# A change to a kernel

A Trainium2 kernel in raw Bass. Each change is traced through the code before it is run; then its result is given, and at the end why.

## The inputs

From the reference program:

~~~python
kernel_name = 'mk_seq_postln_d1_jaxref_r8_3568e0'
~~~

The reference program's inputs, by name, type and shape:

~~~text
L0_attn_x: float32 [2, 1024, 128]
L0_attn_Wq: float32 [128, 128]
L0_attn_bq: float32 [128]
L0_attn_Wk: float32 [128, 128]
L0_attn_bk: float32 [128]
L0_attn_Wv: float32 [128, 128]
L0_attn_bv: float32 [128]
L0_attn_Wo: float32 [128, 128]
L0_attn_bo: float32 [128]
L0_attn_Wpk: float32 [128, 128]
L0_attn_bpk: float32 [128]
L0_attn_Wpq: float32 [128, 128]
L0_attn_bpq: float32 [128]
L0_attn_rel_emb: float32 [128, 128]
L0_ffn_W1: float32 [8, 128, 256]
L0_ffn_b1: float32 [8, 256]
L0_ffn_W3: float32 [8, 128, 256]
L0_ffn_b3: float32 [8, 256]
L0_ffn_W2: float32 [8, 256, 128]
L0_ffn_b2: float32 [8, 128]
L0_ffn_Wg: float32 [128, 8]
L0_ffn_bg: float32 [8]
L0_ffn_Wf: float32 [128, 128]
L0_ffn_bf: float32 [128]
~~~

## The kernel

This version passes the check below. Parts that the changes do not touch are left out, as marked.

~~~python
import concourse.bass as bass
from concourse import mybir
from contextlib import ExitStack
F32 = mybir.dt.float32
BF16 = mybir.dt.bfloat16
F32R = mybir.dt.float32r
ALU = mybir.AluOpType
ACT = mybir.ActivationFunctionType
AX_X = mybir.AxisListType.X
B, T, D = 2, 1024, 128
H, DK = 16, 8
P = 128
NT = T // P
UNITS = B * H
S = 128
# ... lines 16 to 18 left out
QH = 512
SCALE = 1.0 / 24.0 ** 0.5
LOW = -3.0e38
NE, HID = 8, 256
# ... lines 23 to 56 left out
def prologue(nc, a, scr, keep):
    ctx = ExitStack()
    with ctx:
        def sb(name, shape, dt=F32):
            return ctx.enter_context(nc.sbuf_tensor(name, shape, dt))
        def sem(name):
            return ctx.enter_context(nc.semaphore(name))
# ... lines 64 to 85 left out
        ps = [ctx.enter_context(nc.psum_tensor(f"pp{i}", [P, QH], F32)) for i in range(8)]
# ... lines 87 to 134 left out
        def _(pool):
# ... lines 136 to 163 left out
            for half, bound in ((0, HALF), (1, HALF + S)):
                m = keep["pmask"][half * HALF:(half + 1) * HALF, :]
                nc.gpsimd.affine_select(out=m, in_=m, compare_op=ALU.is_ge, fill=0.0,
                                        base=bound - 1 - half * HALF, pattern=[[-1, S]],
                                        channel_multiplier=-1).then_inc(masks, 1)
                pool.wait_ge(masks, 10 + half)
# ... lines 170 to 194 left out
        def _(pe):
            pe.wait_ge(ident_ready, 1)
            step = 0
            def bank():
                if step >= 8:
                    pe.wait_ge(copied, step - 7)
                return ps[step % 8]
# ... lines 202 to 218 left out
            def project(bb):
                nonlocal step
                for which in range(2):
                    for g in (2 * bb, 2 * bb + 1):
                        o = bank()
                        nc.tensor.matmul(o[:], wT[:, which, :], xT[:, g * QH:(g + 1) * QH], start=True, stop=True)\
# ... lines 225 to 235 left out
            for g in range(2):
                o = bank()
                for bb in range(B):
                    for which in range(2):
                        r0 = 4 * H * bb + 2 * H * which
                        last = nc.tensor.matmul(o[r0:r0 + 2 * H, :], ends[:, which, :],
                                                qk[:, which, bb * T + g * QH:bb * T + (g + 1) * QH],
# ... lines 243 to 258 left out
        def _(act):
            copies = [0]
            def evacuate(step):
                act.wait_ge(pe_bank, step + 1)
                o = ps[step % 8]
                if step < 4:
                    nc.scalar.activation(xT[:, step * QH:(step + 1) * QH], o[:], ACT.Copy).then_inc(copied, 1)
# ... lines 266 to 275 left out
                elif step < FAR_AT:
                    bb, i = (0, step - QK0) if step < POS else (1, step - QK1)
                    which, g = i // 2, 2 * bb + i % 2
                    nc.scalar.activation(qk[:, which, g * QH:(g + 1) * QH], o[:], ACT.Identity,
                                         bias=bias[:, which:which + 1]).then_inc(copied, 1)
                else:
                    g = step - FAR_AT
                    nc.scalar.activation(far[:, g * QH:(g + 1) * QH], o[:], ACT.Copy).then_inc(copied, 1)
# ... lines 284 to 315 left out
        def _(v):
# ... lines 317 to 321 left out
            def rest_parts(src, rem, out, done):
                step(nc.vector.tensor_tensor(rem, src, out[0], ALU.subtract))
                step(nc.vector.tensor_copy(out[1], rem))
                nc.vector.tensor_tensor(out[2], rem, out[1], ALU.subtract).then_inc(done, 1)
            def rest_of(c):
# ... lines 327 to 329 left out
                nc.vector.tensor_tensor(rest[:, c % 3, :], chunk_src(*CHUNKS[c]), chunk_part(*CHUNKS[c], 0),
                                        ALU.subtract).then_inc(rest_done, 1)
            def third(c):
                v.wait_ge(rest_done, c + 1)
                v.wait_ge(second_part, c + 1)
                nc.vector.tensor_tensor(chunk_part(*CHUNKS[c], 2), rest[:, c % 3, :], chunk_part(*CHUNKS[c], 1),
                                        ALU.subtract).then_inc(split, 1)
# ... lines 337 to 345 left out
            nc.vector.tensor_scalar(posrel[:, 0:S], pos[:, 0, :], pos[:, 0, 0:1], None, ALU.subtract)
            nc.vector.tensor_scalar(posrel[:, S:S + 1], pos[:, 1, 1:2], pos[:, 1, 0:1], None, ALU.subtract)
            step(nc.vector.tensor_scalar(posrel[:, S + 1:2 * S], pos[:, 1, 1:S], pos[:, 1, 0:1], None, ALU.subtract))
            for which, col, at in ((0, 0, 0), (0, S - 1, H), (1, 0, 0), (1, 1, H)):
                last = nc.vector.tensor_scalar(ends[:, which, at:at + H], hmask[:], pos[:, which, col:col + 1],
                                               None, ALU.mult)
# ... lines 352 to 363 left out
            for g in range(4):
                v.wait_ge(pe_bank, V_AT + g + 1)
                nc.vector.tensor_tensor(keep["v"][:, 4 * g:4 * g + 4, :],
                                        ps[(V_AT + g) % 8][:].rearrange("p (t d) -> p t d", d=D),
                                        bv_row[:].unsqueeze(1).to_broadcast([P, 4, D]), ALU.add).then_inc(v_done, 1)
def inverse_root(nc, step, work, var, out, done, part):
# ... lines 370 to 372 left out
    if part == 0:
        step(nc.vector.tensor_scalar(t1, var, EPS, None, ALU.add))
        step(nc.vector.tensor_scalar(t2.bitcast(I32), t1.bitcast(I32), 1, None, ALU.arith_shift_right))
        step(nc.vector.tensor_scalar(y.bitcast(I32), t2.bitcast(I32), -1, 0x5f3759df, ALU.mult, ALU.add))
    if part > 0:
        step(nc.vector.tensor_tensor(t2, y, y, ALU.mult))
        step(nc.vector.scalar_tensor_tensor(out=t2, in0=t2, scalar=-0.5, in1=t1, op0=ALU.mult, op1=ALU.mult))
        if part < 3:
            step(nc.vector.scalar_tensor_tensor(out=y, in0=t2, scalar=1.5, in1=y, op0=ALU.add, op1=ALU.mult))
        else:
            nc.vector.scalar_tensor_tensor(out=out, in0=t2, scalar=1.5, in1=y, op0=ALU.add, op1=ALU.mult).then_inc(done, 1)
def gate_part(nc, step, t, b, part, done):
    tiles = slice(b * NT, (b + 1) * NT)
# ... lines 386 to 389 left out
    if part == 0:
        step(nc.vector.tensor_reduce(gmax, logit, AX_X, ALU.max))
        nc.vector.tensor_tensor(logit, logit, gmax.unsqueeze(2).to_broadcast([P, NT, NE]), ALU.subtract).then_inc(done, 1)
    if part == 1:
        step(nc.vector.tensor_reduce(gmax, gate, AX_X, ALU.add))
        step(nc.vector.reciprocal(gmax, gmax))
        step(nc.vector.tensor_tensor(gate, gate, gmax.unsqueeze(2).to_broadcast([P, NT, NE]), ALU.mult))
# ... lines 397 to 400 left out
    if part == 4:
        lat = t["later"][:].rearrange("p e f -> p (e f)").unsqueeze(1).to_broadcast([P, NT, NE * NE])
        step(nc.vector.tensor_tensor(fl(t["ties"]), fl(t["ties"]), lat, ALU.mult))
    if part == 5:
        step(nc.vector.tensor_tensor(fl(t["beats"]), fl(t["beats"]), fl(t["ties"]), ALU.add))
    if part == 6:
        step(nc.vector.tensor_reduce(t["rank"][:], t["beats"][:], AX_X, ALU.add))
    if part == 7:
        rank = t["rank"][:]
        step(nc.vector.tensor_scalar(rank, rank, 1.5, None, ALU.is_lt))
        nc.vector.tensor_tensor(t["gwx"][:, b].rearrange("p e t -> p t e"), gate, rank, ALU.mult).then_inc(done, 1)
# ... lines 412 to 419 left out
def attention(nc, a, scr, keep):
    ctx = ExitStack()
    with ctx:
        def sb(name, shape, dt=F32):
            return ctx.enter_context(nc.sbuf_tensor(name, shape, dt))
        def sem(name):
            return ctx.enter_context(nc.semaphore(name))
# ... lines 427 to 445 left out
        pvs = [sb(f"pvs{i}", [P, QH]) for i in range(2)]
# ... lines 447 to 450 left out
        tps = [ctx.enter_context(nc.psum_tensor(f"tps{i}", [P, QH], F32)) for i in range(2)]
        pv = ctx.enter_context(nc.psum_tensor("pv", [P, QH], F32))
        misc = ctx.enter_context(nc.psum_tensor("misc", [P, QH], F32))
# ... lines 454 to 473 left out
        def natural_pieces(t):
# ... lines 475 to 477 left out
            for at, c0, c1, side in ((0, lo, edge, 0), (edge - lo, edge, hi, 1), (hi - lo, 0, lo, 0), (hi, hi, T, 1)):
                while c1 > c0:
                    n = min(c1 - c0, QH - at % QH)
                    if pieces and at % QH and pieces[-1][2:] == (c0, side):
# ... lines 482 to 504 left out
        mv, stats, rstd = keep["mv"], keep["stats"], keep["rstd"]
# ... lines 506 to 525 left out
        def _(sp):
# ... lines 527 to 588 left out
            sp.dma_start(keep["wf"][:], a["L0_ffn_Wf"]).then_inc(keep["wf_in"], 16)
        @block.gpsimd
        def _(pool):
# ... lines 592 to 611 left out
            def add_bias(b, done):
                x = keep["xb"][:, b * NT:(b + 1) * NT, :]
                nc.gpsimd.tensor_tensor(x, x, keep["bo_row"][:].unsqueeze(1).to_broadcast([P, NT, D]), ALU.add)\
# ... lines 615 to 620 left out
            for s in slots():
# ... lines 622 to 624 left out
                if NORM_AT <= s < NORM_AT + 2:
                    g = s - NORM_AT
                    pool.wait_ge(b0_inv, 1)
                    for i in range(4 * g, 4 * g + 4):
                        nc.gpsimd.tensor_scalar(keep["xb"][:, i, :], keep["xb"][:, i, :], mv[:, i, 0:1], rstd[:, i:i + 1],
                                                ALU.subtract, ALU.mult).then_inc(b0_norm, 1)
                if LOW_AT <= s < LOW_AT + 2:
                    g = s - LOW_AT
                    tiles = slice(4 * g, 4 * g + 4)
                    pool.wait_ge(p_done, len(PROJ_AT))
                    pool.wait_ge(p_copied, 4)
                    nc.gpsimd.tensor_tensor(x_lo[:, tiles, :], keep["ctx"][:, tiles, :], x_hi[:, tiles, :], ALU.subtract)\
                        .then_inc(keep["lo0_done"], 1)
                if s == BIAS_AT:
# ... lines 639 to 641 left out
                    nc.gpsimd.tensor_tensor(x, x, keep["bf"][:].unsqueeze(1).to_broadcast([P, NT, D]), ALU.add)\
                        .then_inc(keep["x1_bf0"], 1)
                if not unit(u):
                    if unit(s):
                        set_v(s)
                    if s == UNITS:
# ... lines 648 to 651 left out
                        for n, (w, hi, lo) in enumerate(((w3, w3_hi, w3_lo), (w1, w1_hi, w1_lo))):
                            pool.wait_ge(keep["w_hi_done"], n + 1)
                            nc.gpsimd.tensor_tensor(lo, w, hi, ALU.subtract).then_inc(keep["w_lo_done"], 1)
                    continue
                r = raw[u % 2]
                for kind in range(2):
# ... lines 658 to 665 left out
                    for t in range(NT):
                        last = nc.gpsimd.tensor_scalar(fix[:, t, :], mask[:], r[:, kind, t, col:col + 1], 0.0,
                                                       ALU.mult, ALU.add)
                    last.then_inc(fix_done, 1)
                    pool.wait_ge(fix_done, rel_count(u, kind))
                    nc.gpsimd.tensor_tensor(r[:, kind], r[:, kind], fix[:], ALU.subtract).then_inc(rel_done, 1)
        @block.tensor
        def _(pe):
            def natural(u, t):
# ... lines 675 to 692 left out
                for at, c0, c1, side in natural_pieces(t):
                    nc.tensor.matmul(o[:, at:at + c1 - c0], q[0:M_ROW, t * P:(t + 1) * P], k[0:M_ROW, side, c0:c1],
                                     start=at // QH not in started, stop=False, skip_group_check=True)
                    started.add(at // QH)
                c, x = t * P - lo, HALF + t // 2 * 2 * S + HALF
                nc.tensor.matmul(o[:, c:c + P], pk[:, t % 2, x:x + P], ident[:],
                                 start=False, stop=True, is_transpose=True, skip_group_check=True)
                x = (t + 1) // 2 * 2 * S
                ends = pk[:, (t + 1) % 2, x:x + 2 * HALF]
                if 0 < t < NT - 1:
                    both = o[:, HALF:HALF + 2 * 3 * HALF].rearrange("p (a c) -> p a c", a=2)[:, :, 0:HALF]
                    last = nc.tensor.matmul(both, ends, swap[:],
                                            start=False, stop=True, is_transpose=True, skip_group_check=True)
                else:
                    c = P if t == 0 else 0
                    last = nc.tensor.matmul(o[:, c:c + P], ends, ident[:],
                                            start=False, stop=True, is_transpose=True, skip_group_check=True)
                last.then_inc(nat_done, 1)
            def transposed(u, n):
                kt, half = n // 2, n % 2
# ... lines 713 to 722 left out
                h0, h1 = half * QH, (half + 1) * QH
                first, last = True, None
                n0, n1 = max(h0, (kt - 1) * P), min(h1, (kt + 2) * P)
                for side, c0, c1 in ((1, h0, min(h1, (kt - 1) * P)), (0, max(h0, (kt + 2) * P), h1)):
                    if c1 > c0:
                        last = nc.tensor.matmul(o[:, c0 - h0:c1 - h0], k[0:T_ROWS, side, kt * P:(kt + 1) * P],
                                                q[0:T_ROWS, c0:c1], start=first, stop=False, skip_group_check=True)
                        first = False
                if n1 > n0:
                    for qt, x0 in ((kt - 1, 2 * P), (kt, P), (kt + 1, 0)):
                        c = qt * P
                        if h0 <= c < h1 and 0 <= qt < NT:
                            last = nc.tensor.matmul(o[:, c - h0:c - h0 + P], G[:, qt, x0:x0 + P],
                                                    ident[:], start=first, stop=True,
                                                    is_transpose=True, skip_group_check=True)
                            first = False
                last.then_inc(t_done, 1)
            for s in slots():
                for t in range(NT):
# ... lines 742 to 783 left out
                    if t in RAW_AT and unit(s + 2):
                        u, r = s + 2, RAW_AT[t]
                        kind, half = r // 2, r % 2
# ... lines 787 to 796 left out
                        for i in range(4):
                            tt = 4 * half + i
# ... lines 799 to 826 left out
        def _(act):
            for s in slots():
                for t in range(NT):
# ... lines 830 to 862 left out
                    if t in RAW_AT and unit(s + 2):
                        u, r = s + 2, RAW_AT[t]
                        kind, half = r // 2, r % 2
# ... lines 866 to 869 left out
                        nc.scalar.activation(raw[u % 2][:, kind, 4 * half:4 * half + 4, :].rearrange("p t s -> p (t s)"),
# ... lines 871 to 882 left out
        def _(v):
# ... lines 884 to 886 left out
            for kind, (mask, col) in enumerate(((keep["cmask"], S - 1), (keep["pmask"], 0))):
# ... lines 888 to 891 left out
                for t in range(NT):
                    last = nc.vector.tensor_scalar(tmp[:, t, :], mask[:], r[:, kind, t, col:col + 1], None, ALU.mult)
                last.then_inc(fix_early, 1)
                v.wait_ge(fix_early, kind + 1)
                nc.vector.tensor_tensor(r[:, kind], r[:, kind], tmp, ALU.subtract).then_inc(rel_early, 1)
# ... lines 897 to 906 left out
            def finish(u):
                v.wait_ge(finT_done, u + 1)
                nc.vector.tensor_reduce(csum[:].rearrange("p (h t) n -> p h t n", h=2),
                                        misc[:].rearrange("p (t r h n) -> p h t n r", t=4, r=2, h=2)[:, :, :, 0:DK + 1, :],
                                        AX_X, ALU.add).then_inc(fin_step, 1)
# ... lines 912 to 915 left out
                nc.vector.tensor_tensor(keep["ctx"][:, b * NT:(b + 1) * NT, h * DK:(h + 1) * DK],
                                        csum[:, :, 0:DK], crec[:].unsqueeze(2).to_broadcast([P, NT, DK]),
                                        ALU.mult).then_inc(fin_done, 1)
            for s in slots():
                for t in range(NT):
                    if unit(s):
# ... lines 922 to 931 left out
                        x1 = x0 + hi - lo
                        nc.vector.tensor_tensor_reduce(out=near[u % 2][:, t, x0:x1], in0=nat[t % 2][:, 0:hi - lo],
                                                       in1=skew[u % 2][:, t, x0:x1], scale=1.0, scalar=LOW,
                                                       op0=ALU.add, op1=ALU.max,
# ... lines 936 to 939 left out
                    if s - 1 in PROJ_AT and PROJ_AT[s - 1][0] == "project" and 2 <= t < 6:
# ... lines 941 to 943 left out
                        nc.vector.bn_stats(stats[:, i, :], keep["xb"][:, i, :]).then_inc(b0_stat, 1)
                        if t == 5:
                            v.wait_ge(b0_stat, 4 * g + 4)
                            for i in range(4 * g, 4 * g + 4):
                                last = nc.vector.bn_aggr(mv[:, i, :], stats[:, i, :])
# ... lines 949 to 968 left out
                    if t in SUB_AT and unit(s - 1):
# ... lines 970 to 972 left out
                        for i in SUB_AT[t]:
                            lo, hi = near_cols(i)
                            g = near[u % 2][:, i, lo - (i - 1) * P:hi - (i - 1) * P]
                            nc.vector.tensor_scalar(g, g, m_hat[:, i:i + 1], None, ALU.add).then_inc(sub_done, 1)
                if unit(s):
# ... lines 978 to 985 left out
                    with nc.allow_low_precision(reason="second part of the maximum"):
                        nc.vector.tensor_reduce(mparts[:, 1, :], mx[:], AX_X, ALU.add, negate=True).then_inc(m_done, 1)
# ... lines 988 to 990 left out
                    nc.vector.tensor_reduce(m_hat[:], mparts[:, 0:2, :].rearrange("p a t -> p t a"), AX_X, ALU.add).then_inc(m_hat_done, 1)
                if s in PROJ_AT and PROJ_AT[s][0] == "project":
# ... lines 993 to 996 left out
                    nc.vector.tensor_tensor(x, misc[:], x, ALU.add).then_inc(p_read, 1)
                if s in PROJ_AT and PROJ_AT[s][0] == "gates":
                    v.wait_ge(p_done, len(PROJ_AT))
                    nc.vector.tensor_tensor(keep["logit"][:, 0:NT, :], misc[:, 0:NT * NE].rearrange("p (t e) -> p t e", e=NE),
                                            keep["bg"][:].unsqueeze(1).to_broadcast([P, NT, NE]), ALU.add)\
                        .then_inc(p_read, 1)
def ffn(nc, a, scr, keep, out):
    ctx = ExitStack()
    NTOK = B * NT
    GROUPS = NTOK // 4
    PAIRS = 3
    with ctx:
        def sb(name, shape, dt=F32):
            return ctx.enter_context(nc.sbuf_tensor(name, shape, dt))
        def sem(name):
            return ctx.enter_context(nc.semaphore(name))
# ... lines 1013 to 1015 left out
        w2 = keep["v"][:].rearrange("p (e c) o -> p e c o", c=2)
        w2_hi, w2_lo = (sb(n, [P, NE, 2, D], F32R) for n in ("w2_hi", "w2_lo"))
        b1, b3, wg, bg = (keep[n] for n in ("b1", "b3", "wg", "bg"))
        wf, bf, b2rep = keep["wf"], keep["bf"], keep["b2rep"]
        nmr = sb("nmr", [P, NTOK])
        tile_mask = sb("tile_mask", [NT * NE, NT])
        b2diag = sb("b2diag", [NT * NE, NT, D])
        xT = sb("xT2", [P, NT, P])
        y = keep["raw"][0][:].rearrange("p a t s -> p (a t) s")
        acc = keep["raw"][1][:].rearrange("p a t s -> p (a t s)").rearrange("p (g q) -> p g q", g=GROUPS)
        x1 = keep["xb"]
        stats, mv, rstd, logit, epsc = (keep[n] for n in ("stats", "mv", "rstd", "logit", "epsc"))
        gates = dict((n, keep[n]) for n in ("logit", "gate", "gmax", "rank", "gwx", "later"))
        pairs = keep["ctx"][:, 0:NT, :].rearrange("p t d -> p (t d)").rearrange("p (a t e f) -> p a t e f", a=2, t=NT, e=NE)
        gates["beats"], gates["ties"] = pairs[:, 0], pairs[:, 1]
        gate, gwx = keep["gate"], keep["gwx"]
        gwT = [sb(f"gwT{b}", [NT * NE, P]) for b in range(B)]
        h3b = [sb(f"h3b{i}", [P, QH]) for i in range(2)]
        hg = [sb(f"hg{i}", [P, 2, QH]) for i in range(2)]
        hf = [sb(f"hf{i}", [P, 2, QH]) for i in range(2)]
        h_hi, h_lo = (sb(n, [P, PAIRS, 2, QH], F32R) for n in ("h_hi", "h_lo"))
        gated = [sb(f"gated{i}", [P, QH]) for i in range(2)]
        weight = keep["probs"]
        warm = sb("warm", [P, 1])
        ps = [ctx.enter_context(nc.psum_tensor(f"pf{i}", [P, QH], F32)) for i in range(8)]
        UP = 5
        DOWN, SIDE = (5, 6), 7
        w_gate, b_up = keep["w_gate"], keep["b_up"]
        w2_in = [sem(f"w2_in{i}") for i in range(2)]
        w2_hi_done, w2_lo_done = sem("w2_hi_done"), sem("w2_lo_done")
        b2_in, wf_in, tm = keep["b2_in"], keep["wf_in"], sem("tm")
        ctxT, ctxT_c, proj, yadd = sem("ctxT"), sem("ctxT_c"), sem("proj"), sem("yadd")
        dv, rs, rt, rr, x1_done, x1_bf = (sem(n) for n in ("dv", "rs", "rt", "rr", "x1_done", "x1_bf"))
        st_done, x_lo_rest = sem("st_done"), sem("x_lo_rest")
        x1T, x1T_c, lg, lgc = sem("x1T"), sem("x1T_c"), sem("lg"), sem("lgc")
        glog, gexp, gwd, gwTd, gwTc, bd = (sem(n) for n in ("glog", "gexp", "gwd", "gwTd", "gwTc", "bd"))
        g_out = sem("g_out")
# ... lines 1053 to 1059 stand in the diff
        units = [(g, e, c) for g in range(GROUPS) for e in range(NE) for c in range(2)]
        PER_GROUP = 2 * NE
        LAST = len(units) - 1
        DOWN_LAG = 5
        entries = []
        for g in range(GROUPS):
            for e in (0, 1, 2, 3, 4, NE, 5, 6, 7):
                entries.append((g, e, PER_GROUP * g + (14 if e == NE else 2 * e + DOWN_LAG)))
        ENTRY = {(g, e): k for k, (g, e, _) in enumerate(entries)}
        def freed(k):
            g, e, _ = entries[k]
            at = k - (NE + 1) * g
            if e == NE:
                return added, NE * g + at
            return mixed, NE * g + at + 1 - (at > 5)
        def adds(k):
            return NE * (k // (NE + 1)) + k % (NE + 1)
        def wait_high(eng, n):
            if n // 2 < LAST // 2:
                eng.wait_ge(hid, n // 2 + 1)
            else:
                eng.wait_ge(last_hi, n % 2 + 1)
        def reused(eng, pair):
            if pair >= PAIRS:
                g, e, _ = units[2 * (pair - PAIRS)]
                eng.wait_ge(down, ENTRY[g, e] + 1)
        HALF_G = GROUPS // B
# ... lines 1087 to 1098 left out
        def group(halves, g):
            i = 4 * (g % HALF_G)
            return halves[g // HALF_G][:, i:i + 4, :]
        def tile1(g, i):
            return 4 * (g - HALF_G) + i
        @block.sync
        def _(sp):
            w2v = a["L0_ffn_W2"].rearrange("e (c p) o -> p e c o", p=P)
            for i in range(2):
                part = slice(i * NE // 2, (i + 1) * NE // 2)
                sp.dma_start(w2[:, part], w2v[:, part]).then_inc(w2_in[i], 16)
            def weights(g):
                half = g % HALF_G
                if g >= HALF_G:
                    sp.wait_ge(mixed, NE * (g - HALF_G + 1))
                for e0, e1, done in ((0, 2, g_first[half]), (2, NE, g_rest[half])):
                    src = bass.AP(scr["gates"], ((g // HALF_G) * NE + e0) * NT * P + 4 * half * P,
                                  [[0, P], [NT * P, e1 - e0], [1, QH]])
                    sp.dma_start(weight[:, NE * half + e0:NE * half + e1, :], src).then_inc(done, 16)
            def gates_out(b):
                sp.wait_ge(gwTc, b + 1)
                sp.dma_start(scr["gates"][b], gwT[b][:]).then_inc(g_out, 16)
                sp.wait_ge(g_out, 16 * (b + 1))
            gates_out(0)
            weights(0)
            weights(1)
            gates_out(1)
            weights(2)
            weights(3)
            ov = out.rearrange("b (t p) d -> p (b t) d", p=P)
            for g in range(GROUPS):
                if g < HALF_G:
                    sp.wait_ge(od_act, 4 * g + 4)
                elif g == HALF_G:
                    sp.wait_ge(od_pool, 4)
                else:
                    sp.wait_ge(od_last, 4)
                sp.dma_start(ov[:, 4 * g:4 * g + 4, :], y[:, 4 * g:4 * g + 4, :]).then_inc(stored, 16)
            sp.wait_ge(stored, 16 * GROUPS)
        @block.gpsimd
# ... lines 1139 to 1148 stand in the diff
            pool.wait_ge(b2_in, 16 * NE)
            pool.wait_ge(tm, 1)
# ... lines 1151 to 1157 stand in the diff
                    pool.wait_ge(x1T_c, g - HALF_G + 1)
                    i = tile1(g, 0)
                    nc.gpsimd.tensor_tensor(group(x_lo, g), xT[:, i:i + 4, :], group(x_hi, g), ALU.subtract).then_inc(x_lo_rest, 1)
                if m == BIAS_M:
                    pool.wait_ge(x1T, GROUPS - HALF_G)
                if BIAS_M <= m < BIAS_M + NT:
                    i = NT + m - BIAS_M
                    nc.gpsimd.tensor_tensor(x1[:, i, :], x1[:, i, :], bf[:], ALU.add).then_inc(x1_bf, 1)
            pool.wait_ge(rr2, 1)
            for i in range(NT, NT + 4):
                nc.gpsimd.tensor_scalar(y[:, i, :], y[:, i, :], mv[:, i, 0:1], rstd[:, i:i + 1],
                                        ALU.subtract, ALU.mult).then_inc(od_pool, 1)
        @block.tensor
        def _(pe):
            def transposes(g, src, done):
                for i in range(4):
                    last = nc.tensor.transpose(ps[SIDE][:, i * P:(i + 1) * P], src[:, 4 * g + i, :], ident[:])
                last.then_inc(done, 1)
            def project(g):
                pe.wait_ge(ctxT_c, g - HALF_G + 1)
                for i in range(4):
                    last = nc.tensor.matmul(ps[SIDE][:, i * P:(i + 1) * P], xT[:, tile1(g, i), :], keep["woT"][:],
                                            start=True, stop=True)
                last.then_inc(proj, 1)
            def down_entry(k):
                g, e, _ = entries[k]
                if k >= 2:
                    pe.wait_ge(*freed(k - 2))
                o = ps[DOWN[k % 2]]
                if e == NE:
                    pe.wait_ge(bd, NT)
                    for i in range(4):
                        last = nc.tensor.matmul(o[:, i * P:(i + 1) * P], b2diag[:, 4 * (g % HALF_G) + i, :],
                                                gwT[g // HALF_G][:], start=True, stop=True)
                else:
                    pe.wait_ge(w2_hi_done, e // (NE // 2) + 1)
                    pe.wait_ge(w2_lo_done, e // (NE // 2) + 1)
                    pair = NE * g + e
                    hi, lo = h_hi[:, pair % PAIRS], h_lo[:, pair % PAIRS]
                    for c in range(2):
                        wait_high(pe, 2 * pair + c)
# ... lines 1199 to 1208 stand in the diff
                pe.wait_ge(added, NE * (g + 1))
                pe.wait_ge(wf_in, 16)
                for i in range(4):
                    last = nc.tensor.matmul(ps[bank][:, i * P:(i + 1) * P], acc[:, g, i * P:(i + 1) * P], wf[:],
                                            start=True, stop=True)
                last.then_inc(fin, 1)
            k = 0
            pe.wait_ge(keep["w_hi_done"], 2)
            pe.wait_ge(keep["w_lo_done"], 2)
            pe.wait_ge(keep["lo0_done"], 2)
            for n, (g, e, c) in enumerate(units):
                if n % PER_GROUP == 0 and g >= HALF_G:
                    pe.wait_ge(x1T_c, g - HALF_G + 1)
                    pe.wait_ge(x_lo_rest, g - HALF_G + 1)
                if n in GWT_AT:
                    b = GWT_AT[n]
                    if b == 0:
                        pe.wait_ge(keep["gw0_done"], 1)
                    else:
                        pe.wait_ge(gwd, 1)
                        pe.wait_ge(lgc, 1)
                    nc.tensor.transpose(ps[SIDE][0:NT * NE, 0:P], gwx[:, b].rearrange("p e t -> p (e t)"), ident[:])\
                        .then_inc(gwTd, 1)
                x_h, x_l = group(x_hi, g), group(x_lo, g)
                for j, w_h, w_l in ((2 * n, w3_hi, w3_lo), (2 * n + 1, w1_hi, w1_lo)):
                    if j >= UP:
                        if (j - UP) % 2 == 0:
                            pe.wait_ge(h3c, (j - UP) // 2 + 1)
                        else:
                            pe.wait_ge(hgd, (j - UP) // 2 + 1)
                    o, cols = ps[j % UP], slice(c * P, (c + 1) * P)
                    nc.tensor.matmul(o[:], w_h[:, e, cols], x_h, start=True, stop=False)
                    nc.tensor.matmul(o[:], w_l[:, e, cols], x_h, start=False, stop=False)
                    nc.tensor.matmul(o[:], w_h[:, e, cols], x_l, start=False, stop=True).then_inc(up, 1)
                if n in CONTEXT_AT:
                    g2 = CONTEXT_AT[n]
                    if g2 == HALF_G:
# ... lines 1246 to 1249 left out
                if n in PROJECT_AT:
                    g2 = PROJECT_AT[n]
                    if g2 == HALF_G:
# ... lines 1253 to 1256 left out
                if n in TOKENS_AT:
                    g2 = TOKENS_AT[n]
                    pe.wait_ge(x1_done, 4 * (g2 - HALF_G) + 4)
                    if g2 == HALF_G:
                        pe.wait_ge(yadd, 2)
                    else:
                        pe.wait_ge(x1T_c, 1)
                    transposes(g2, x1, x1T)
                if n == GATES_AT:
                    pe.wait_ge(x1T_c, 2)
                    pe.wait_ge(w_gate, 32)
                    for i in range(NT):
                        last = nc.tensor.matmul(ps[SIDE][:, i * NE:(i + 1) * NE], xT[:, i, :], wg[:], start=True, stop=True)
                    last.then_inc(lg, 1)
                while k < len(entries) and entries[k][2] == n:
                    if entries[k][1] == NE:
                        pe.wait_ge(gwTc, entries[k][0] // HALF_G + 1)
                    down_entry(k)
                    k += 1
                if n in FINAL_AT:
                    g2 = FINAL_AT[n]
                    if g2 == 0:
                        pe.wait_ge(gwTc, 2)
                    else:
                        pe.wait_ge(fy, g2)
# ... lines 1282 to 1288 stand in the diff
                return x.rearrange("p t d -> p (t d)")
            def silu_high(pair):
                act.wait_ge(hgd, 2 * pair + 2)
                reused(act, pair)
                nc.scalar.activation(h_hi[:, pair % PAIRS], hg[pair % 2][:], ACT.Silu).then_inc(hid, 1)
            def silu_full(pair):
                if pair >= 2:
                    act.wait_ge(lod, 2 * (pair - 1))
                nc.scalar.activation(hf[pair % 2][:], hg[pair % 2][:], ACT.Silu).then_inc(hfd, 1)
            def silu_last(c):
                pair = LAST // 2
                act.wait_ge(hgd, 2 * pair + c + 1)
                if c == 0:
                    reused(act, pair)
                nc.scalar.activation(h_hi[:, pair % PAIRS, c, :], hg[pair % 2][:, c, :], ACT.Silu).then_inc(last_hi, 1)
                if c == 0:
                    act.wait_ge(lod, 2 * (pair - 1))
                nc.scalar.activation(hf[pair % 2][:, c, :], hg[pair % 2][:, c, :], ACT.Silu).then_inc(last_f, 1)
            nc.scalar.activation(warm[:], epsc[:], ACT.Silu)
            act.wait_ge(b_up, 32)
            for n, (g, e, c) in enumerate(units):
                if n in GWT_AT:
                    b = GWT_AT[n]
                    act.wait_ge(gwTd, b + 1)
                    nc.scalar.activation(gwT[b][:], ps[SIDE][0:NT * NE, 0:P], ACT.Copy).then_inc(gwTc, 1)
                act.wait_ge(up, 2 * n + 1)
                if n >= 2:
                    act.wait_ge(hgd, n - 1)
                nc.scalar.activation(h3b[n % 2][:], ps[2 * n % UP][:], ACT.Identity, bias=b3[:, e, c:c + 1])\
                    .then_inc(h3c, 1)
                if n in CONTEXT_AT:
                    g2 = CONTEXT_AT[n]
                    act.wait_ge(ctxT, g2 - HALF_G + 1)
                    i = tile1(g2, 0)
                    nc.scalar.activation(flat(xT[:, i:i + 4, :]), ps[SIDE][:], ACT.Copy).then_inc(ctxT_c, 1)
                if n in TOKENS_AT:
                    g2 = TOKENS_AT[n]
                    act.wait_ge(x1T, g2 - HALF_G + 1)
                    i = tile1(g2, 0)
                    nc.scalar.activation(flat(group(x_hi, g2)), ps[SIDE][:], ACT.Copy)
                    nc.scalar.activation(flat(xT[:, i:i + 4, :]), ps[SIDE][:], ACT.Copy).then_inc(x1T_c, 1)
# ... lines 1330 to 1333 left out
                if n == ROOT_AT:
                    act.wait_ge(rs, 2)
                    nc.scalar.activation(rstd[:, NT:NTOK], mv[:, NT:NTOK, 1], ACT.Sqrt, bias=epsc[:]).then_inc(rt, 1)
                if n == NORM_AT:
                    act.wait_ge(rr, 1)
                if NORM_AT <= n < NORM_AT + 4:
                    for i in range(NT + 2 * (n - NORM_AT), NT + 2 * (n - NORM_AT) + 2):
                        nc.scalar.activation(x1[:, i, :], y[:, i, :], ACT.Identity, bias=nmr[:, i:i + 1],
                                             scale=rstd[:, i:i + 1]).then_inc(x1_done, 1)
                if n == GATES_AT + 2:
                    act.wait_ge(glog, 1)
                    nc.scalar.activation(gate[:, NT:NTOK, :], logit[:, NT:NTOK, :], ACT.Exp).then_inc(gexp, 1)
                if n == LAST:
# ... lines 1347 to 1349 left out
            act.wait_ge(rs2, GROUPS - 1)
            i = NTOK - 4
# ... lines 1352 to 1356 left out
            act.wait_ge(rs2, GROUPS)
            nc.scalar.activation(rstd[:, i:NTOK], mv[:, i:NTOK, 1], ACT.Sqrt, bias=epsc[:]).then_inc(rt2, 1)
        @block.vector
        def _(v):
# ... lines 1361 to 1365 left out
            def stats_of(g):
                for i in range(4 * g, 4 * g + 4):
                    nc.vector.bn_stats(stats[:, i, :], y[:, i, :]).then_inc(st_done, 1)
            def means_of(g, count, done):
                v.wait_ge(st_done, count)
                for i in range(4 * g, 4 * g + 4):
                    last = nc.vector.bn_aggr(mv[:, i, :], stats[:, i, :])
                last.then_inc(done, 1)
            def residual(g):
                v.wait_ge(proj, g - HALF_G + 1)
                nc.vector.tensor_tensor(y[:, 4 * g:4 * g + 4, :].rearrange("p t d -> p (t d)"), ps[SIDE][:],
                                        keep["xb"][:, 4 * g:4 * g + 4, :].rearrange("p t d -> p (t d)"),
                                        ALU.add).then_inc(yadd, 1)
            def output(g, bank):
                v.wait_ge(fin, g + 1)
                if g == 0:
                    v.wait_ge(keep["x1_bf0"], 1)
                if g == HALF_G:
                    v.wait_ge(x1_bf, NT)
                nc.vector.tensor_tensor(y[:, 4 * g:4 * g + 4, :].rearrange("p t d -> p (t d)"), ps[bank][:],
                                        x1[:, 4 * g:4 * g + 4, :].rearrange("p t d -> p (t d)"), ALU.add).then_inc(fy, 1)
            def weigh(k):
                g, e, _ = entries[k]
                v.wait_ge(down, k + 1)
                if e == NE:
                    return
                half, use = g % HALF_G, g // HALF_G + 1
                v.wait_ge(g_first[half] if e < 2 else g_rest[half], 16 * use)
                if k >= 2 and adds(k - 2):
                    v.wait_ge(added, adds(k - 2))
                dst = acc[:, g, :] if e == 0 else gated[k % 2][:]
                nc.vector.tensor_tensor(dst, ps[DOWN[k % 2]][:], weight[:, NE * half + e, :], ALU.mult).then_inc(mixed, 1)
            def accumulate(k):
                g, e, _ = entries[k]
                if e == 0:
                    return
                if adds(k - 1) > NE * g:
                    v.wait_ge(added, adds(k - 1))
                if e != NE:
                    v.wait_ge(*freed(k))
                part = ps[DOWN[k % 2]] if e == NE else gated[k % 2]
                nc.vector.tensor_tensor(acc[:, g, :], part[:], acc[:, g, :], ALU.add).then_inc(added, 1)
            def inverses(tiles, done):
                step(nc.vector.reciprocal(rstd[:, tiles], rstd[:, tiles]))
                nc.vector.scalar_tensor_tensor(out=nmr[:, tiles], in0=mv[:, tiles, 0], scalar=-1.0, in1=rstd[:, tiles],
                                               op0=ALU.mult, op1=ALU.mult).then_inc(done, 1)
            nc.vector.tensor_reduce(tile_mask[:], ident[0:NT * NE, 0:NT * NE].rearrange("p (e t) -> p t e", e=NE),
                                    AX_X, ALU.add).then_inc(tm, 1)
            k = added_up = 0
            for n, (g, e, c) in enumerate(units):
                v.wait_ge(h3c, n + 1)
                v.wait_ge(up, 2 * n + 2)
                if n >= 4:
                    v.wait_ge(hid, n // 2 - 1)
                    v.wait_ge(hfd, n // 2 - 1)
                nc.vector.scalar_tensor_tensor(out=hg[n // 2 % 2][:, c, :], in0=ps[(2 * n + 1) % UP][:], scalar=b1[:, e, c:c + 1],
                                               in1=h3b[n % 2][:], op0=ALU.add, op1=ALU.mult).then_inc(hgd, 1)
                if n < 4:
                    half = slice((n % 2) * NE // 2, (n % 2 + 1) * NE // 2)
                    if n < 2:
                        v.wait_ge(w2_in[n], 16)
                        nc.vector.tensor_copy(w2_hi[:, half], w2[:, half]).then_inc(w2_hi_done, 1)
                    else:
                        v.wait_ge(w2_hi_done, n - 1)
                        nc.vector.tensor_tensor(w2_lo[:, half], w2[:, half], w2_hi[:, half], ALU.subtract).then_inc(w2_lo_done, 1)
                if k < len(entries) and entries[k][2] + 1 == n:
                    weigh(k)
                    k += 1
                if added_up < len(entries) and entries[added_up][2] + 2 == n:
                    accumulate(added_up)
                    added_up += 1
                if n in RESIDUAL_AT:
                    residual(RESIDUAL_AT[n])
                if n in STATS_AT:
                    v.wait_ge(yadd, STATS_AT[n] - HALF_G + 1)
                    stats_of(STATS_AT[n])
                if n in MEANS_AT:
                    means_of(MEANS_AT[n], 4 * (MEANS_AT[n] - HALF_G + 1), rs)
                if n == ROOT_AT + 1:
                    v.wait_ge(rt, 1)
                    inverses(slice(NT, NTOK), rr)
                if n == GATES_AT + 1:
                    v.wait_ge(lg, 1)
                    nc.vector.tensor_tensor(logit[:, NT:NTOK, :], ps[SIDE][:, 0:NT * NE].rearrange("p (t e) -> p t e", e=NE),
                                            bg[:].unsqueeze(1).to_broadcast([P, NT, NE]), ALU.add).then_inc(lgc, 1)
                    v.wait_ge(lgc, 1)
                if n in GATE_PARTS:
                    if GATE_PARTS[n] == 1:
                        v.wait_ge(gexp, 1)
                    gate_part(nc, step, gates, 1, GATE_PARTS[n], glog if GATE_PARTS[n] == 0 else gwd)
                if n in OUT_AT:
                    output(OUT_AT[n], SIDE)
                if n in OUT_STATS_AT:
                    v.wait_ge(fy, OUT_STATS_AT[n] + 1)
# ... lines 1460 to 1481 stand in the diff
            step(nc.vector.reciprocal(rstd[:, i:NTOK], rstd[:, i:NTOK]))
            for i in range(NTOK - 4, NTOK):
                nc.vector.tensor_scalar(y[:, i, :], y[:, i, :], mv[:, i, 0:1], rstd[:, i:i + 1],
                                        ALU.subtract, ALU.mult).then_inc(od_last, 1)
NAMES = ["L0_attn_x", "L0_attn_Wq", "L0_attn_bq", "L0_attn_Wk", "L0_attn_bk", "L0_attn_Wv", "L0_attn_bv",
         "L0_attn_Wo", "L0_attn_bo", "L0_attn_Wpk", "L0_attn_bpk", "L0_attn_Wpq", "L0_attn_bpq", "L0_attn_rel_emb",
         "L0_ffn_W1", "L0_ffn_b1", "L0_ffn_W3", "L0_ffn_b3", "L0_ffn_W2", "L0_ffn_b2", "L0_ffn_Wg", "L0_ffn_bg",
         "L0_ffn_Wf", "L0_ffn_bf"]
def build(nc, a, out):
    scr = {
        "qparts": nc.dram_tensor("qparts", [UNITS, 3, DK, T], BF16, kind="Internal"),
        "kparts": nc.dram_tensor("kparts", [UNITS, 3, DK, T], BF16, kind="Internal"),
        "far": nc.dram_tensor("far_rows", [P, 3, T], BF16, kind="Internal"),
        "tab": nc.dram_tensor("pos_parts", [3, P, 2 * S], BF16, kind="Internal"),
        "gates": nc.dram_tensor("gates_by_expert", [B, NT * NE, P], F32, kind="Internal"),
        "ring": nc.dram_tensor("skew_ring", [2, 2, NT * P, 2 * S], F32, kind="Internal"),
    }
    ctx = ExitStack()
    with ctx:
        keep = {}
        for name, shape, dt in (("ident", [P, P], F32), ("swap", [P, P], F32), ("identb", [P, P], BF16), ("cmask", [P, S], F32),
                                ("pmask", [P, S], F32), ("woT", [P, P], F32), ("bo_row", [P, D], F32),
# ... lines 1504 to 1507 left out
        keep["probs"] = ctx.enter_context(nc.sbuf_tensor("probs", [P, 16, QH], F32))
        keep["tab"] = ctx.enter_context(nc.sbuf_tensor("tab", [P, 2, H, S], BF16))
        keep["rawqk"] = ctx.enter_context(nc.sbuf_tensor("rawqk", [P, 4, T], BF16))
        keep["raw"] = [ctx.enter_context(nc.sbuf_tensor(f"raw{i}", [P, 2, NT, S], F32)) for i in range(2)]
# ... lines 1512 to 1515 left out
        NTOK = B * NT
        for name, shape in (("stats", [P, NTOK, 6]), ("mv", [P, NTOK, 2]), ("rstd", [P, NTOK]), ("epsc", [P, 1]),
                            ("logit", [P, NTOK, NE]), ("gate", [P, NTOK, NE]), ("gmax", [P, NTOK]),
                            ("wf", [P, D]), ("bf", [P, D]), ("b2rep", [NT * NE, D]),
# ... lines 1520 to 1552 left out
~~~

## The check

Each version is built for the chip and then run in the instruction-level simulator with its race detector on. The run must end, and the outputs must be finite and agree with the reference within bounds. A version can fail by a data race, a semaphore race, a deadlock, NaN or inf, wrong values, a read of memory that it has not written, or a refusal by the build. The simulator fills memory that was never written with NaN and refuses most reads of bytes that still belong to an earlier tile.

## Change 1, to the kernel above

~~~diff
--- before.py
+++ after.py
@@ -1053,7 +1053,7 @@
         g_first, g_rest = ([sem(f"{n}{i}") for i in range(2)] for n in ("g_first", "g_rest"))
         up, h3c, hgd, hfd = (sem(n) for n in ("up", "h3c", "hgd", "hfd"))
         hid, lod, last_hi, last_f, lo_last = (sem(n) for n in ("hid", "lod", "last_hi", "last_f", "lo_last"))
-        down, mixed, added = sem("down"), sem("mixed"), sem("added")
+        down, mixed, added, last_w = sem("down"), sem("mixed"), sem("added"), sem("last_w")
         fin, fy, rs2, rt2, rr2 = (sem(n) for n in ("fin", "fy", "rs2", "rt2", "rr2"))
         od_act, od_pool, od_last, stored = (sem(n) for n in ("od_act", "od_pool", "od_last", "stored"))
         block = ctx.enter_context(nc.Block())
@@ -1139,10 +1139,7 @@
         def _(pool):
             def low(n):
                 wait_high(pool, n)
-                if n // 2 < LAST // 2:
-                    pool.wait_ge(hfd, n // 2 + 1)
-                else:
-                    pool.wait_ge(last_f, 1)
+                pool.wait_ge(hfd, n // 2 + 1)
                 pair, c = n // 2, n % 2
                 nc.gpsimd.tensor_tensor(h_lo[:, pair % PAIRS, c, :], hf[pair % 2][:, c, :], h_hi[:, pair % PAIRS, c, :],
                                         ALU.subtract).then_inc(lod, 1)
@@ -1151,7 +1148,7 @@
             for i in range(NT):
                 nc.gpsimd.tensor_scalar(b2diag[:, i, :], b2rep[:], tile_mask[:, i:i + 1], 0.0, ALU.mult, ALU.add)\
                     .then_inc(bd, 1)
-            for m in range(LAST):
+            for m in range(LAST - 1):
                 low(m)
                 if m in LOW_M:
                     g = LOW_M[m]
@@ -1199,10 +1196,10 @@
                         nc.tensor.matmul(o[:], w2_hi[:, e, c, :], hi[:, c, :], start=c == 0, stop=False)
                         nc.tensor.matmul(o[:], w2_lo[:, e, c, :], hi[:, c, :], start=False, stop=False)
                     for c in range(2):
-                        if 2 * pair + c < LAST:
+                        if pair < LAST // 2:
                             pe.wait_ge(lod, 2 * pair + c + 1)
                         else:
-                            pe.wait_ge(lo_last, 1)
+                            pe.wait_ge(lo_last, c + 1)
                         last = nc.tensor.matmul(o[:], w2_hi[:, e, c, :], lo[:, c, :], start=False, stop=c == 1)
                 last.then_inc(down, 1)
             def final(g, bank):
@@ -1282,7 +1279,19 @@
                     final(g2, SIDE)
             for rest in range(k, len(entries)):
                 down_entry(rest)
-            final(GROUPS - 1, 1)
+            g = GROUPS - 1
+            pe.wait_ge(added, NE * GROUPS - 1)
+            pe.wait_ge(hgd, LAST)
+            for i in range(4):
+                nc.tensor.matmul(ps[0][:, i * P:(i + 1) * P], acc[:, g, i * P:(i + 1) * P], wf[:],
+                                 start=True, stop=False, skip_group_check=True)
+            last_part = gated[(len(entries) - 1) % 2]
+            for i in range(4):
+                pe.wait_ge(last_w, i // 2 + 1)
+                last = nc.tensor.matmul(ps[0][:, i * P:(i + 1) * P], last_part[:, i * P:(i + 1) * P], wf[:],
+                                        start=False, stop=True, skip_group_check=True)
+                if i % 2 == 1:
+                    last.then_inc(fin, 1)
         @block.scalar
         def _(act):
             def flat(x):
@@ -1460,22 +1469,34 @@
                     stats_of(OUT_STATS_AT[n])
                 if n in OUT_MEANS_AT:
                     means_of(OUT_MEANS_AT[n], NT + 4 * (OUT_MEANS_AT[n] + 1), rs2)
-            for j in range(added_up, len(entries) - 1):
-                if j >= k:
-                    weigh(j)
-                accumulate(j)
-            pair = LAST // 2
-            v.wait_ge(last_hi, 2)
-            v.wait_ge(last_f, 2)
-            nc.vector.tensor_tensor(h_lo[:, pair % PAIRS, 1, :], hf[pair % 2][:, 1, :], h_hi[:, pair % PAIRS, 1, :], ALU.subtract)\
-                .then_inc(lo_last, 1)
+            pair, end = LAST // 2, len(entries)
+            accumulate(end - 4)
+            weigh(end - 3)
+            for c in range(2):
+                v.wait_ge(last_hi, c + 1)
+                v.wait_ge(last_f, c + 1)
+                nc.vector.tensor_tensor(h_lo[:, pair % PAIRS, c, :], hf[pair % 2][:, c, :], h_hi[:, pair % PAIRS, c, :],
+                                        ALU.subtract).then_inc(lo_last, 1)
+            accumulate(end - 3)
+            weigh(end - 2)
+            accumulate(end - 2)
+            v.wait_ge(down, end)
+            v.wait_ge(added, adds(end - 3))
+            for half in range(2):
+                cols = slice(half * QH // 2, (half + 1) * QH // 2)
+                nc.vector.tensor_tensor(gated[(end - 1) % 2][:, cols], ps[DOWN[(end - 1) % 2]][:, cols],
+                                        weight[:, NE * ((GROUPS - 1) % HALF_G) + NE - 1, cols], ALU.mult).then_inc(last_w, 1)
             v.wait_ge(rt2, 1)
             inverses(slice(0, NTOK - 4), rr2)
-            weigh(len(entries) - 1)
-            accumulate(len(entries) - 1)
-            output(GROUPS - 1, 1)
-            v.wait_ge(fy, GROUPS)
-            stats_of(GROUPS - 1)
+            for half in range(2):
+                i = NTOK - 4 + 2 * half
+                v.wait_ge(fin, GROUPS + half)
+                nc.vector.tensor_tensor(y[:, i:i + 2, :].rearrange("p t d -> p (t d)"),
+                                        ps[0][:, half * QH // 2:(half + 1) * QH // 2],
+                                        x1[:, i:i + 2, :].rearrange("p t d -> p (t d)"), ALU.add).then_inc(fy, 1)
+                v.wait_ge(fy, GROUPS + half)
+                for j in (i, i + 1):
+                    nc.vector.bn_stats(stats[:, j, :], y[:, j, :]).then_inc(st_done, 1)
             means_of(GROUPS - 1, NT + 4 * GROUPS, rs2)
             v.wait_ge(rt2, 2)
             i = NTOK - 4
~~~

### Trace

1. The diff, in order.
   - Semaphores: adds `last_w`.
   - Pool `low`: drops the `last_f` branch. The loop becomes `range(LAST - 1)`.
   - PE `down_entry`: the last pair now waits on `lo_last` for both c.
   - PE tail: `final(GROUPS - 1, 1)` becomes eight matmuls into `ps[0]`: four from `acc`, then four from `gated`. `fin` rises twice.
   - Vector tail: unrolled entries, two `h_lo` subtractions, two half products into `gated` with `last_w`, and a half-by-half output from `ps[0]`.

2. Constants: `NTOK` = 16, `GROUPS` = 4, `HALF_G` = 2, `LAST` = 63, 64 units. Each group's entries run e = 0,1,2,3,4,8,5,6,7, so there are 36. For g = 3, k = 27..35 carry n = 53, 55, 57, 59, 61, 62, 63, 65, 67.

3. Does the unrolled Vector tail cover the same entries? In the loop, `entries[k][2] + 1 == n` reaches k = 32 at n = 63, and `+ 2` reaches entry 31. What is left is accumulate 32, weigh 33, accumulate 33, weigh 34, accumulate 34, then entry 35. With `end` = 36 the new calls are exactly 32, 33, 33, 34, 34, and entry 35 by hand. No entry is lost or doubled.

4. Pool: `range(62)` runs `low(0)`..`low(61)`, so `lod` ends at 62. The largest `lod` wait printed on PE is 2*30+1+1 = 62, for pair 30. ACT's `silu_last` waits for `lod` 60. No printed wait needs 63. `LOW_M` and `BIAS_M` are in left-out lines, so whether m = 62 carried work cannot be read.

5. Pair 31: Vector waits `last_hi` c+1 and `last_f` c+1, then writes `h_lo[:, 1, c, :]`. That slot held pair 28. ACT's `reused(act, 31)` waits `down` 32, entry 31 being pair 28, before `last_hi`, so PE's readers are done. PE waits `lo_last` 1 and then 2, which Vector alone increments, in that order. The destination dtype and operation match the removed instruction.

6. Could the new order block?
   - `accumulate(32)` needs `added` 28 and makes 29.
   - `weigh(33)` needs `down` 34. PE's entry 33 needs `freed(31)` = `mixed` 29 and `lod` 60, both reachable. `mixed` becomes 30.
   - The two `h_lo` pieces need ACT only, whose `hgd` waits of 63 and 64 were met in the loop.
   - `accumulate(33)` makes `added` 30. `weigh(34)` needs `down` 35, and PE's entry 34 needs `added` 29. `accumulate(34)` makes 31.
   - Entry 35 on PE needs `mixed` 30 and `lo_last` 2, both already issued. Every wait is fed by earlier work.

7. The hand-written product: `v.wait_ge(added, adds(end - 3))` is `adds(33)` = 24 + 6 = 30, so `gated[1]` has been read by accumulate 33. The source is `ps[6]`, since `DOWN[1]` = 6, guarded by `down` 36. The weight index is 8*1 + 7 = 15. The load wait `g_rest[1]` 32 was passed on this queue by `weigh(33)`. PE reads `gated[35 % 2]`, the same buffer, behind `last_w` 1 or 2.

8. Is `ps[0]` free when PE starts the tail? The up products use `ps[j % UP]`. The last j with j % 5 == 0 is 125 = 2*62 + 1, read by Vector at n = 62, which raises `hgd` to 63. `pe.wait_ge(hgd, LAST)` waits for 63. The bank is free.

9. PE's `added` wait is 31, meaning `acc[:, 3]` holds everything but entry 35. The sum acc·wf + gated·wf therefore gives the old result, provided the second set really adds. `wf_in` was waited in earlier `final` calls on PE.

10. Does the second set add? All four first products go to one bank: `ps[0]` is [128, 512] fp32, 2 KiB. Each carries `start=True, stop=False`:
    - i = 0 clears the bank's written bits and sets those of columns 0–127.
    - i = 1 also has `start=True`. The Trainium skill's PSUM page states that such a matmul clears bits over the whole 2 KiB bank on the quadrants written, not only the output's columns. With 128 partitions that is all four quadrants. Bits for 0–127 are now clear, and 128–255 are set.
    - i = 2 leaves only 256–383 set.
    - i = 3 leaves only 384–511 set.
    
    The data stay in place throughout.

11. The second set has `start=False`. The same page says such a matmul overwrites where the bit is clear and adds where it is set. So i = 0 overwrites columns 0–127 with `gated`·wf, and i = 1 and 2 do the same for 128–255 and 256–383. Only i = 3 adds. `skip_group_check=True` is on all eight, so the interleaved groups are evidently not left to that check. Nothing re-sets the bits in between, because PE executes matmuls in program order and nothing else writes them.

12. Size of the effect: tiles 12, 13 and 14 of the output lose acc·wf, which is seven of eight experts plus the b2 term. They keep only expert 7's part plus `x1`. Layer normalisation follows, so the numbers stay finite but those 384 tokens are wrong. Older `final` calls used `start=True, stop=True` once per column block with no later add, so the clearing did no harm there.

13. Half-by-half output: `fin` reaches 3 from earlier groups, 4 after i = 1 and 5 after i = 3. Vector waits 4 and reads `ps[0][:, 0:256]`, while PE's i = 2, 3 may still be writing columns 256–511 of the same bank. No wait orders these. The skill's rule is to guard by bank × quadrant, so this is a possible bank conflict. `inverses` sits before the read and gives PE time, but it is not an ordering. The bytes are disjoint, so a checker that works by address would not report it.

14. Remaining counts: `fy` goes 3 → 4 → 5, with waits 4 and 5 just after each add. `st_done` gains two per half, reaching NT + 16 = 24 for `means_of`. `rr2` still precedes the output, so Pool's normalisation of tiles 8–11 is fed. None of this blocks.

15. Weighing: the cleared written bits lose most of the sum on every schedule, in three of the last four tiles. The same-bank overlap in step 13 depends on timing and on the granularity of the check, so it ranks second. The forecast is a run that ends with finite but wrong values.

Verdict before the run: it gives wrong values (chance of passing: 4 in 100).

### Result

The version failed with a data race.

~~~text
PsumBankConflict: PSUM bank conflict (core 0): DVE READ(pf0) and the earlier PE WRITE(pf0) both use PSUM bank 0, partitions 0-31, and nothing orders them: the earlier instruction is PE instruction #4784 and engine DVE is only synchronized with PE instructions through #4782.
Prior Instruction I-14081 :  PE Matmult wait:S[last_w]>=2 out=[dt.float32@pf0_set+384:[[512, 128], [1, 128]]] in=[dt.float32@wf_set:[[128, 128], [1, 128]], dt.float32@gated1_set+384:[[512, 128], [1, 128]]] start_tensor_calc=False stop_tensor_calc=True tile_size=(128, 128) tile_position=(0, 0)  update:S[fin]++1
Current Instruction I-15115 : DVE TensorTensor wait:S[fin]>=4 out=[dt.float32@raw0_set+1536:[[2048, 128], [1, 256]]] in=[dt.float32@pf0_set:[[512, 128], [1, 256]], dt.float32@xb_set+1536:[[2048, 128], [1, 256]]] op=AluOpType.add  update:S[fy]++1
~~~

## Trying a fix

Step 13: DVE I-15115, at `fin` 4, reads pf0 while PE I-14081 (#4784) writes it from column 384; DVE is synchronized through #4782. Separate banks per half must cure it. Steps 10 and 11 name the second fault: only each bank's first matmul may carry `start=True`.

~~~diff
--- before.py
+++ after.py
@@ -1282,12 +1282,12 @@
             g = GROUPS - 1
             pe.wait_ge(added, NE * GROUPS - 1)
-            pe.wait_ge(hgd, LAST)
+            pe.wait_ge(hgd, LAST + 1)
             for i in range(4):
-                nc.tensor.matmul(ps[0][:, i * P:(i + 1) * P], acc[:, g, i * P:(i + 1) * P], wf[:],
-                                 start=True, stop=False, skip_group_check=True)
+                nc.tensor.matmul(ps[i // 2][:, i * P:(i + 1) * P], acc[:, g, i * P:(i + 1) * P], wf[:],
+                                 start=i % 2 == 0, stop=False, skip_group_check=True)
             last_part = gated[(len(entries) - 1) % 2]
             for i in range(4):
                 pe.wait_ge(last_w, i // 2 + 1)
-                last = nc.tensor.matmul(ps[0][:, i * P:(i + 1) * P], last_part[:, i * P:(i + 1) * P], wf[:],
+                last = nc.tensor.matmul(ps[i // 2][:, i * P:(i + 1) * P], last_part[:, i * P:(i + 1) * P], wf[:],
                                         start=False, stop=True, skip_group_check=True)
                 if i % 2 == 1:
@@ -1493,5 +1493,5 @@
                 v.wait_ge(fin, GROUPS + half)
                 nc.vector.tensor_tensor(y[:, i:i + 2, :].rearrange("p t d -> p (t d)"),
-                                        ps[0][:, half * QH // 2:(half + 1) * QH // 2],
+                                        ps[half][:, half * QH // 2:(half + 1) * QH // 2],
                                         x1[:, i:i + 2, :].rearrange("p t d -> p (t d)"), ALU.add).then_inc(fy, 1)
                 v.wait_ge(fy, GROUPS + half)
~~~

`fin` 4 now follows the last write to `ps[0]`, and `fin` 5 the last to `ps[1]`. In each bank one start clears the bits, the second block overwrites and sets its own, and the `gated` products add. The new risk is reuse of `ps[1]`: its last product, j = 126, is read by ACT before `h3c` 64, which `hgd` 64 follows. That wait is reachable. A pass is likely unless left-out lines hide another fault. Chance of passing: 90 in 100.

The patched version passed the check.

The patched version passed, so the conflict is gone and both output halves agree; it was not run on a chip. The patch cures the fault and keeps the two signals. The separate banks and the fewer starts came in one patch and were not tested apart. Waiting for `fin` 5 before both reads would order them too, giving up the overlap. `hgd` 64 adds nothing beyond `added` 31.

## Why change 1 failed

The deciding rule, in the message and in the Trainium skill's PSUM page alike, is bank × 32-partition quadrant; disjoint columns do not help.

The kernel before the change raised `fin` once, after all four matmuls of `final(GROUPS - 1, 1)`, so its read came after every write.

A chip can meet this fault (not run): an overlap raises `PSUM_COLLISION` and mostly returns wrong data to a reader, though `inverses` may delay the read past the writes.

The trace in hindsight. Step 13 had the right pair and the right rule, then discounted it: "The bytes are disjoint, so a checker that works by address would not report it." That granularity was assumed, although the check had announced a race detector, and the result reports the bank conflict as a data race. Step 15 repeated the error with "depends on timing" and ranked the conflict second, so its forecast of wrong values missed the fault that was reported. For a detector that asks whether anything orders two accesses, the missing order is fixed by the printed waits: the increment of `fin` to 4 comes from the i = 1 matmul, so on every schedule it orders neither the i = 2 nor the i = 3 write before the read. The conflict is then met at the read, before any output can be compared.

Steps 10 to 12 recount correctly. Their fault would likely give wrong values too, but no run showed it alone. The patched version does not have it: `start=i % 2 == 0` clears each bank once.

To carry over. When one completion signal over a PSUM bank is split into several, check at each reader's wait whether matmuls issued after that signal still write the same bank and quadrants, whatever their columns, with nothing else to order them and the read. Also count the `start=True` matmuls per bank and quadrant before later adds.
